# A change to a kernel

A Trainium2 kernel in raw Bass. Each change is traced through the code before it is run; then its result is given, and at the end why.

## The inputs

From the reference program:

~~~python
kernel_name = 'mk_adaln_d1_jaxref_r4_dd7f69'
_drawn_inputs = setup_inputs
def setup_inputs(seed: int=0):
    np.random.seed(seed)
    _w = jnp.asarray
    def _L0_attn_setup():
        import jax, jax.numpy as jnp
        import numpy as np
        BH = 32
        BW = 32
        key = jax.random.key(seed)
        k1, k2, k3, k4 = jax.random.split(key, 4)
        B, S, K, N = (2, 512, 1024, 1024)
        data = jax.random.normal(k1, (B, S, K), dtype=jnp.float32)
        weight = jax.random.normal(k2, (N, K), dtype=jnp.float32) * 0.02
        bias = jax.random.normal(k3, (N,), dtype=jnp.float32) * 0.02
        Nb, Kb = (N // BH, K // BW)
        block_on = jax.random.uniform(k4, (Nb, Kb)) < 0.3
        mask = jnp.repeat(jnp.repeat(block_on, BH, axis=0), BW, axis=1).astype(jnp.int32)
        return {'data': data, 'mask': mask, 'weight': weight, 'bias': bias}
    _L0_attn_in = _L0_attn_setup()
    def _L0_ffn_setup():
        import jax, jax.numpy as jnp
        import numpy as np
        D_MODEL = 1024
        D_FF = 2752
        def _dequant_matmul(x, w_int, s):
            w = w_int.astype(jnp.float32) * s
            return x @ w.T
        key = jax.random.key(seed)
        ks = jax.random.split(key, 7)
        x = jax.random.normal(ks[0], (4, 512, D_MODEL), dtype=jnp.float32)
        gate_w = jax.random.randint(ks[1], (D_FF, D_MODEL), -128, 128, dtype=jnp.int32)
        up_w = jax.random.randint(ks[2], (D_FF, D_MODEL), -128, 128, dtype=jnp.int32)
        down_w = jax.random.randint(ks[3], (D_MODEL, D_FF), -128, 128, dtype=jnp.int32)
        gate_s = jax.random.uniform(ks[4], (D_FF, 1), dtype=jnp.float32) * 0.01
        up_s = jax.random.uniform(ks[5], (D_FF, 1), dtype=jnp.float32) * 0.01
        down_s = jax.random.uniform(ks[6], (D_MODEL, 1), dtype=jnp.float32) * 0.01
        return {'x': x, 'gate_w': gate_w, 'gate_s': gate_s, 'up_w': up_w, 'up_s': up_s, 'down_w': down_w, 'down_s': down_s}
    _L0_ffn_in = _L0_ffn_setup()
    _L0_c = _w((lambda *s: np.random.randn(*s).astype(np.float32) * 0.05)(1, 1024))
    _L0_wmod = _w((lambda *s: np.random.randn(*s).astype(np.float32) * 0.05)(1024, 6 * 1024) * 1024 ** (-0.5))
    _d = {'L0_attn_data': _L0_attn_in['data'], 'L0_attn_mask': _L0_attn_in['mask'], 'L0_attn_weight': _L0_attn_in['weight'], 'L0_attn_bias': _L0_attn_in['bias'], 'L0_ffn_gate_w': _L0_ffn_in['gate_w'], 'L0_ffn_gate_s': _L0_ffn_in['gate_s'], 'L0_ffn_up_w': _L0_ffn_in['up_w'], 'L0_ffn_up_s': _L0_ffn_in['up_s'], 'L0_ffn_down_w': _L0_ffn_in['down_w'], 'L0_ffn_down_s': _L0_ffn_in['down_s'], 'L0_c': _L0_c, 'L0_wmod': _L0_wmod}
    _x0 = _d['L0_attn_data']
    _d['L0_attn_data'] = jax.random.normal(jax.random.fold_in(jax.random.key(seed), 1), (1, 2048, 1024), dtype=_x0.dtype)
    del _x0
    return _d
def setup_inputs(seed=0):
    import zlib
    import numpy as np
    out = dict(_drawn_inputs(seed))
    spreads = {}
    factors = {'L0_attn_bias': 7.937}
    for name, (base, spread) in spreads.items():
        noise = np.random.default_rng([zlib.crc32(name.encode()), seed]).standard_normal(out[name].shape)
        drawn = base * np.exp(spread * noise) if base else spread * noise
        out[name] = jnp.asarray(drawn.astype(out[name].dtype))
    for name, factor in factors.items():
        out[name] = (out[name] * factor).astype(out[name].dtype)
    return out
~~~

## The kernel

This version passes the check below. Parts that the changes do not touch are left out, as marked.

~~~python
from contextlib import ExitStack
import concourse.bass as bass
from concourse import mybir
F32 = mybir.dt.float32
F16 = mybir.dt.float16
I32 = mybir.dt.int32
ALU = mybir.AluOpType
ACT = mybir.ActivationFunctionType
AXX = mybir.AxisListType.X
P = 128
EPS = 1e-5
GATE_FLOOR = 0.25
def adaln_kernel(nc, data, mask, weight, bias, gate_w, gate_s, up_w, up_s, down_w, down_s, c_in, wmod, out):
    T, D = data.shape[1], data.shape[2]
# ... lines 15 to 19 left out
    NT = T // P
    H = 512
    FT = F // P
# ... lines 23 to 25 left out
    assert FL == P // 2 and NF % 2 == 0 and D == 2 * H and KA == KT * Q
    BT = H // P
    NB = T // H
# ... lines 29 to 33 left out
    LO = 2048.0
# ... lines 35 to 37 left out
    x1_d = nc.dram_tensor("x1_scratch", (NT, P, D), F32).ap()
    h_d = nc.dram_tensor("h_scratch", (NT, P, 2 * D), F16).ap()
    h_blk = h_d.rearrange("(b t) p e -> b p t e", t=BT)
# ... lines 41 to 47 left out
    with ExitStack() as ctx:
        ctx.enter_context(nc.allow_non_contiguous_dma(reason="the scales of the weights, once, 22 KB"))
        def sem(name):
            return ctx.enter_context(nc.semaphore(name))
        wgu = ctx.enter_context(nc.sbuf_tensor("wgu", [P, FT * 2 * D + D], F16))
        wgu_u = wgu[:, :].rearrange("p (u e) -> p u e", e=D)
        gbs = ctx.enter_context(nc.sbuf_tensor("gbs", [P, D], F32))
# ... lines 55 to 76 left out
        NS = 3
        stg = [carve(0, 4 * D, I32) for _ in range(NS)]
        trn = [carve(0, 4 * D, I32) for _ in range(NS)]
        h2 = carve(1, 2 * 2 * H * NF, F16).rearrange("p (s c t) -> p s c t", s=2, c=NF)
        wd = carve(1, 2 * NF * D, F16).rearrange("p (c d) -> p c d", c=NF)
        hT_in = carve(1, 2 * 2 * D * BT, F16).rearrange("p (t e) -> p t e", t=BT)
        hT = hT_in.rearrange("p t (s c k) -> p s c t k", s=2, c=KT)
        stage1 = top[1]
        io = [carve(1, 4 * H) for _ in range(4)]
        tmp = carve(1, 4 * H)
# ... lines 87 to 92 left out
        silu = carve(1, 4 * H)
# ... lines 94 to 97 left out
        PIECE = KT * H
        mp = [pre[:, 8192 + PIECE * k:8192 + PIECE * (k + 1)] for k in range(NM)]
        mp.append(pre[:, 8192 - PIECE:8192])
        mp += [work[:, (NF * s + 4) * H // 2:(NF * s + 4) * H // 2 + PIECE] for s in range(2)]
# ... lines 102 to 106 left out
        acc = [acc_a, hf, acc_a, hf, acc_a, gbs[:, :]]
# ... lines 108 to 132 left out
        pA = ctx.enter_context(nc.psum_tensor("pA", [P, 4, H], F32))
        pB = ctx.enter_context(nc.psum_tensor("pB", [P, 4, H], F32))
        z1T, z2T = pB[:, 0:2, :], pB[:, 2:4, :]
        colp = pB[:, 2, 0:2 * KT]
        colp2 = pA[:, 1, 0:2 * KT]
        sump = [bank[:, 0:QB * KT] for bank in (pA[:, 2], pA[:, 3], pA[:, 1], pB[:, 3])]
        rowp = [pB[:, 2:4, :].rearrange("p h n -> p (h n)"),
                pB[:, 0:2, :].rearrange("p h n -> p (h n)")]
# ... lines 141 to 149 left out
        piece_scaled = sem("piece_scaled")
# ... lines 151 to 162 left out
        gb_ready = sem("gb_ready")
# ... lines 164 to 175 left out
        xg_ready = sem("xg_ready")
# ... lines 177 to 184 left out
        unit_loaded = [sem(f"unit_loaded{k}") for k in range(NS)]
        unit_turned = sem("unit_turned")
# ... lines 187 to 190 left out
        ht_loaded = sem("ht_loaded")
# ... lines 192 to 195 left out
        down_done = sem("down_done")
        down_read = sem("down_read")
        tmp_ready = sem("tmp_ready")
        scaled = sem("scaled")
        res_ready = sem("res_ready")
        x1_loaded = [sem(f"x1_loaded{k}") for k in range(4)]
# ... lines 202 to 209 stand in the diff
        assert GU % 2 == 0 and (ND - 1) % GU == 0
        def dn_unit(j, i):
            return GU // FC * j + i // FC, i % FC
        primed = (h2_done, res_ready, dn_turned, dn_cast, down_read)
        PRIMED = 1
        NCONST = 12
        block = ctx.enter_context(nc.Block())
        class Tile:
            def __init__(self, j, o):
                self.j, self.o = j, o
                self.n, self.half, self.par = 2 * j + o, j + o // 2, o % 2
            def __add__(self, d):
                return Tile(self.j, self.o + d)
        LAST = NT - 1
        FIRST_LOOPED, PAIRS = 5, (NT - 8) // 2
        def static(t, lo, hi):
            return not isinstance(t.n, int) or lo <= t.n <= hi
        def each_tile(eng, step, first=0):
            for i in range(first, FIRST_LOOPED):
                step(Tile(0, i))
            with eng.Fori(0, PAIRS) as j:
                step(Tile(j, FIRST_LOOPED))
                step(Tile(j, FIRST_LOOPED + 1))
            for i in range(FIRST_LOOPED + 2 * PAIRS, NT + 1):
                step(Tile(0, i))
        def units(t):
            if static(t, 2, LAST):
# ... lines 237 to 244 stand in the diff
            return {0: [], 1: [], 2: [], 3: [Tile(0, 0)], 4: [Tile(0, 1), Tile(0, 2)]}.get(t.n if isinstance(t.n, int) else None, [t + (-2)])
        def mask_quarter(eng, q):
            w = wst[q % 2].rearrange("p (b i) -> p b i", i=Q)
            bits = msum[q].rearrange("p (b o) -> p b o", o=1).to_broadcast([P, QB * KT, Q])
            eng.tensor_tensor(w, w, bits, ALU.mult).then_inc(w_masked[q % 2], 1)
        def halves_of(v, h, src):
            if v in (2, 5):
                return [(acc[v][:, h * H:(h + 1) * H], src)]
# ... lines 253 to 255 left out
        def wait_summed(eng, m):
            if m in DVE_SUMMED:
                eng.wait_ge(dve_summed, DVE_SUMMED[m])
            else:
                eng.wait_ge(pool_summed, POOL_SUMMED[m])
        @block.sync
        def _(sp):
            def load_x(t):
                sp.dma_start(xt[t.par], x_v[t.n]).then_inc(x_loaded[t.par], 16)
            def load_piece(m):
                if NM <= m < 3 * NM:
                    wait_summed(sp, m - NM)
                elif m == 3 * NM:
# ... lines 269 to 276 stand in the diff
                    for a in range(A):
                        rows = slice(Q * a, Q * (a + 1))
                        if isinstance(c, int) and c == FT:
                            for gg in range(2):
                                sp.dma_start(dst[rows, 2 * gg:2 * gg + 2], gu_l[gg][a]).then_inc(unit_loaded[s], 16)
                        else:
                            sp.dma_start(dst[rows], gu_v[g][c, a]).then_inc(unit_loaded[s], 16)
# ... lines 284 to 297 left out
            load_x(Tile(0, 0))
            load_piece(0)
            load_piece(1)
            load_x(Tile(0, 1))
# ... lines 302 to 310 left out
            for i in range(2):
                sp.wait_ge(x_copied, i + 1)
                sp.wait_ge(z_done[0], i + 1)
                load_x(Tile(0, i + 2))
            for m in range(6, 10):
                load_piece(m)
            def step(t):
                if static(t, 1, LAST - 3):
                    sp.wait_ge(z_done[0], t.n + 2)
                    sp.wait_ge(xg_ready, t.n + 2)
# ... lines 321 to 334 stand in the diff
            load_piece(11)
            sp.wait_ge(t_done[0], NT)
            sp.dma_start(ds, down_s.rearrange("n o -> o n").to_broadcast([P, D])).then_inc(ds_loaded, 16)
            sp.wait_ge(unit_cast, NU)
            def load_dn(j, i):
                dq, fq = dn_unit(j, i)
                if not isinstance(j, int) or j or i >= 2:
                    sp.wait_ge(dn_turned, GU * j + i - 1 + PRIMED)
# ... lines 343 to 345 left out
            with sp.Fori(0, ND // GU) as j:
                for i in range(GU):
                    load_dn(j, i)
            sp.wait_ge(dn_turned, ND - 1 + PRIMED)
# ... lines 350 to 352 left out
            sp.wait_ge(dn_cast, ND + PRIMED)
            G = 2 * BT
            def load_x1(b, g):
                if not isinstance(b, int) or b or g >= 4:
                    sp.wait_ge(res_stored[g % 4], 32 * b + 16 * (g // 4))
                sp.dma_start(io[g % 4], x1_d[BT * b + g // 2, :, (g % 2) * H:(g % 2 + 1) * H])\
                  .then_inc(x1_loaded[g % 4], 16)
            def store_block(b, last):
                for k in range(2):
                    sp.wait_ge(x1_stored[k], 16 * NT // 2)
                for g in range(4):
                    load_x1(b, g)
                if not last:
# ... lines 366 to 372 stand in the diff
                      .then_inc(res_stored[g % 4], 16)
                    if g < 4:
                        load_x1(b, g + 4)
            store_block(0, False)
            with sp.Fori(1, NB - 1) as b:
                store_block(b, False)
            store_block(NB - 1, True)
            for k in range(4):
                sp.wait_ge(res_stored[k], 16 * (2 * NT // 4))
        @block.gpsimd
        def _(pool):
# ... lines 384 to 397 left out
            for k, s in enumerate(primed):
                pool.memset(spare[:, k:k + 1], 0.0).then_inc(s, PRIMED)
# ... lines 400 to 405 left out
            def rstd_of(L, n):
                pool.wait_ge(mv_done[L], n + 1)
                pool.tensor_tensor(ve[L], mv[L][:, 1:2], eps, ALU.add).then_inc(ve_done[L], 1)
                pool.wait_ge(ve_done[L], n + 1)
                pool.tensor_tensor(rstd[L], ve[L], mhalf, ALU.pow).then_inc(rstd_done[L], 1)
            def add_bias(t):
                pool.wait_ge(x_loaded[t.par], 16 * t.half + 16)
                pool.tensor_tensor(xg[t.par], xt[t.par], gab, ALU.add).then_inc(xg_ready, 1)
            rstd_of(0, 0)
            pool.tensor_copy(xg[0], xt[0]).then_inc(x_copied, 1)
# ... lines 416 to 422 stand in the diff
                n = KT // 2
                while n > 1:
                    link(pool.tensor_tensor(w[:, 0:n], w[:, 0:n], w[:, n:2 * n], ALU.add))
                    n //= 2
# ... lines 427 to 432 stand in the diff
                mask_quarter(pool, q)
            def lo_part(r):
                pool.wait_ge(hi_ready, r.n + 1)
                pool.tensor_tensor(hs[r.par][:, 1, :], hf, hs[r.par][:, 0, :], ALU.subtract).then_inc(lo_ready, 1)
                pool.wait_ge(lo_ready, r.n + 1)
                pool.dma_start(h_d[r.n], hs[r.par].rearrange("p s e -> p (s e)")).then_inc(h_stored[r.par], 16)
            def step(t):
                tile = t.n if isinstance(t.n, int) else None
                if tile == 3:
                    pool.wait_ge(bounds_in, 4)
                    pool.partition_all_reduce(bma, bmx, P, bass.bass_isa.ReduceOp.max).then_inc(bounds_out, 1)
                if static(t, 0, LAST - 2):
                    rstd_of(0, t.n + 2)
                if tile in (1, 2):
                    sum_right(tile + 2)
                if tile == 0:
                    pool.wait_ge(ga_ready, 1)
                    pool.wait_ge(x_copied, 2)
                    for i in range(2):
                        pool.tensor_tensor(xg[i], xg[i], gab, ALU.add).then_inc(xg_ready, 1)
                for r in trailing(t):
                    lo_part(r)
                if static(t, 0, LAST):
                    rstd_of(1, t.n)
                    pool.wait_ge(x1_ready, t.n + 1)
                if static(t, 0, LAST - 2):
                    add_bias(t + 2)
                if static(t, 0, LAST):
# ... lines 461 to 476 stand in the diff
            act.wait_ge(c_loaded, 16)
            act.activation(csil, cvec, ACT.Silu).then_inc(silu_c_done, 1)
            def scale_right(v):
                m = 2 * v + 1
                act.wait_ge(piece_loaded[SLOT[m]], PIECE_COUNT[m])
                w = mp[SLOT[m]].rearrange("p (t n) -> p t n", t=KT)
                for t in range(KT):
                    last = act.activation(w[:, t], w[:, t], ACT.Copy, scale=csil[:, t:t + 1])
# ... lines 485 to 490 stand in the diff
            act.wait_ge(cols1_ready, 2)
            def shift_scale(dst, src, L):
                for c in range(KT):
                    last = act.activation(dst[:, c, :], src[:, c, :], ACT.Identity,
                                          scale=colm[:, (2 * L + 1) * KT + c:(2 * L + 1) * KT + c + 1],
                                          bias=colm[:, 2 * L * KT + c:2 * L * KT + c + 1])
# ... lines 497 to 500 left out
            def turn_out(t):
                act.wait_ge(t_done[0], t.n + 1)
                if static(t, 2, NT):
                    act.wait_ge(attn_done, t.n - 1)
                shift_scale(hT1[t.par], z1T_c, 0).then_inc(hT1_ready, 1)
            turn_out(Tile(0, 0))
            act.dma_start(gab, bias.rearrange("(o n) -> o n", o=1).to_broadcast([P, D])).then_inc(bias_loaded, 16)
            for s_in, s_col, r in ((gate_s, sgs, 0), (up_s, sus, P // 2)):
                for a in range(A):
# ... lines 510 to 517 stand in the diff
                act.wait_ge(t_done[1], r.n + 1)
                if static(r, 1, NT):
                    act.wait_ge(lo_ready, r.n)
                shift_scale(hf_c, z2T_c, 1).then_inc(hf_ready, 1)
                act.wait_ge(hf_ready, r.n + 1)
                if static(r, 2, NT):
                    act.wait_ge(h_stored[r.par], 16 * r.half)
                act.activation(hs[r.par][:, 0, :], hf, ACT.Copy).then_inc(hi_ready, 1)
            def step(t):
                tile = t.n if isinstance(t.n, int) else None
                if static(t, 0, LAST - 1):
                    turn_out(t + 1)
                if tile in (1, 2):
                    scale_right(tile + 2)
                if tile == 2:
# ... lines 533 to 541 stand in the diff
                    second_input(Tile(0, 2))
                    wait_summed(act, 9)
                    cast_units(t)
                else:
# ... lines 546 to 551 stand in the diff
                act.wait_ge(h2_done, n + PRIMED)
                act.activation(silu, pA[:, 2 * k, :], ACT.Silu, scale=sgs[:, bass.ds(c, 1)]).then_inc(silu_done, 1)
                act.wait_ge(h2_done, n + 1 + PRIMED)
                act.activation(h2[:, 0, c, :], pA[:, 2 * k + 1, :], ACT.Copy, scale=1.0 / LO).then_inc(h2hi_done, 1)
            def last_tile_out(n):
                k, lo_h, up_h = 2 * ((NF - 1) % 2), slice(0, FL), slice(FL, P)
                act.wait_ge(gu_done, n + 1)
                act.wait_ge(h2_done, n + PRIMED)
                act.activation(silu[up_h], pA[lo_h, k, :], ACT.Silu, scale=sgs[lo_h, FT:NF]).then_inc(silu_done, 1)
                act.wait_ge(h2_done, n + 1 + PRIMED)
                act.activation(h2[lo_h, 0, FT, :], pA[up_h, k, :], ACT.Copy, scale=1.0 / LO)
                act.activation(h2[up_h, 0, FT, :], pA[up_h, k, :], ACT.Copy, scale=1.0 / LO).then_inc(h2hi_done, 1)
            def dn_out(j, i):
                dq, fq = dn_unit(j, i)
                act.wait_ge(dn_turned, GU * j + i + 1 + PRIMED)
                dst = wd[:, CF * fq:CF * (fq + 1), bass.ds(P * dq, P)]
                act.activation(dst, dtrn.rearrange("p (c d) -> p c d", c=CF), ACT.Copy).then_inc(dn_cast, 1)
            def last_dn_out():
                act.wait_ge(dn_turned, ND + PRIMED)
                act.activation(wd[0:FL, FT, :], dlast_trn[0:FL, :], ACT.Copy)
                act.activation(wd[FL:P, FT, :], dlast_trn[FL:P, :], ACT.Copy, scale=1.0 / LO).then_inc(dn_cast, 1)
            def out_half(q, k):
                act.wait_ge(down_done, q + 1)
                act.wait_ge(res_ready, q + PRIMED)
                act.activation(tmp, pB[:, 2 * k, :], ACT.Copy).then_inc(tmp_ready, 1)
            def down_out(b):
                with act.Fori(0, BT) as ts:
                    for k in range(2):
                        out_half(2 * BT * b + 2 * ts + k, k)
            tile_out(0, 0, 0)
            second_input(Tile(0, LAST))
            tile_out(1, 1, 1)
            for k in range(2):
                act.wait_ge(x1_stored[k], 16 * NT // 2)
                act.wait_ge(h_stored[k], 16 * NT // 2)
            act.wait_ge(gb_ready, 1)
            with act.Fori(0, ND // GU) as j:
                i = 0
                for k, count in enumerate(UNITS_AFTER):
                    tile_out(4 * j + 2 + k, 4 * j + 2 + k, k % 2)
                    for _ in range(count):
                        dn_out(j, i)
# ... lines 594 to 601 stand in the diff
                with act.Fori(0, FT // 2) as j:
                    for k in range(2):
                        tile_out(NF * b + 2 * j + k, 2 * j + k, k)
                tile_out(NF * b + FT - 1, FT - 1, 0)
                last_tile_out(NF * b + FT)
                down_out(b)
        @block.tensor
        def _(pe):
            def transpose(L, t):
# ... lines 611 to 613 left out
                if static(t, 1, NT):
# ... lines 615 to 618 left out
            def attend(t, h, ks=range(KT)):
                if h == 0:
                    pe.wait_ge(hT1_ready, t.n + 1)
                    if static(t, 2, NT):
                        pe.wait_ge(pair_free, t.n - 1)
                for c in ks:
                    last = pe.matmul(pA[:, 2 * t.par + h, :], hT1[t.par][:, c, :], wT[:, c, h * H:(h + 1) * H],
# ... lines 626 to 634 left out
            def gate_row(v, dst):
                for h in range(2):
                    wait_summed(pe, 2 * v + h)
                for h in range(2):
                    last = pe.matmul(dst[:, h * H:(h + 1) * H], two.to_broadcast([P, P]), acc[v][:, h * H:(h + 1) * H],
# ... lines 640 to 645 left out
            transpose(0, Tile(0, 0))
# ... lines 647 to 652 left out
            attend(Tile(0, 0), 0, range(KT // 2))
            mask_total_of(2)
            mask_total_of(3)
            transpose(0, Tile(0, 1))
            attend(Tile(0, 0), 0, range(KT // 2, KT))
            attend(Tile(0, 1), 0)
            for k in range(2):
                pe.wait_ge(w_turned[k], 2)
            attend(Tile(0, 0), 1)
            gate_row(2, rowp[0])
            transpose(0, Tile(0, 2))
            attend(Tile(0, 1), 1)
            def step(t):
                tile = t.n if isinstance(t.n, int) else None
                if static(t, 0, LAST):
                    attend(t, 0)
                if static(t, 0, LAST - 1):
                    transpose(0, t + 1)
                if tile == 4:
                    transpose(1, Tile(0, 1))
# ... lines 673 to 676 left out
                if static(t, 0, LAST):
                    attend(t, 1)
                if tile == 3:
                    pe.wait_ge(pair_free, 3)
                    for v in (3, 4):
                        columns(v, colp2[:, KT * (v - 3):KT * (v - 2)])
                if tile == 4:
# ... lines 684 to 690 stand in the diff
                        for s in range(2):
                            last = pe.matmul(pA[:, 2 * k + g, :], wgu_u[:, 2 * c + g, P * kc:P * (kc + 1)], hT[:, s, kc],
                                             start=(kc == 0 and s == 0), stop=(kc == KT - 1 and s == 1))
                last.then_inc(gu_done, 1)
            def last_gate_up(n):
                pe.wait_ge(pair_free, NT + n - 1)
# ... lines 697 to 701 left out
            def down(b, ts, k):
                q = 2 * BT * b + 2 * ts + k
                pe.wait_ge(pair_free, NT + NF * b + FT)
                for c in range(FT):
                    for s in range(2):
                        pe.matmul(pB[:, 2 * k + s, :], h2[:, s, c, bass.ds(P * ts, P)], wd[:, c, k * H:(k + 1) * H],
                                  start=(c == 0), stop=(c == FT - 1 and s == 1))
                pe.wait_ge(pair_free, NT + NF * b + NF)
                pe.matmul(pB[:, 2 * k, :], h2[:, 0, FT, bass.ds(P * ts, P)], wd[:, FT, k * H:(k + 1) * H],
                          start=False, stop=True).then_inc(down_done, 1)
                pe.wait_ge(down_read, q + PRIMED)
            def ffn_block(b, first):
                pe.wait_ge(unit_cast, NU)
                if first:
# ... lines 716 to 723 stand in the diff
                last_gate_up(NF * b + FT)
                pe.wait_ge(hf_ready, NT)
                pe.wait_ge(gb_ready, 1)
                pe.wait_ge(dn_cast, ND + PRIMED)
                with pe.Fori(0, BT) as ts:
                    for k in range(2):
                        down(b, ts, k)
            ffn_block(0, True)
            with pe.Fori(1, NB) as b:
                ffn_block(b, False)
        @block.vector
        def _(dve):
# ... lines 736 to 741 left out
            def stats(L, n, src):
                for h in range(2):
                    dve.bn_stats(bnst[L][:, 6 * h:6 * h + 6], src[:, h * H:(h + 1) * H])
                dve.drain()
                dve.bn_aggr(mv[L], bnst[L]).then_inc(mv_done[L], 1)
            def normalise(L, t):
                z, src = ((z1, xt[t.par]), (z2, x1[t.par]))[L]
                dve.wait_ge(rstd_done[L], t.n + 1)
                if static(t, 1, NT):
                    dve.wait_ge(t_done[L], t.n)
                dve.tensor_scalar(z.rearrange("p (c a i) -> p a c i", c=KT, a=A),
                                  src.rearrange("p (a c i) -> p a c i", c=KT, a=A),
                                  mv[L][:, 0:1], rstd[L], ALU.subtract, ALU.mult).then_inc(z_done[L], 1)
# ... lines 755 to 758 left out
            def residual(t):
                dve.wait_ge(attn_done, t.n + 1)
                if static(t, 2, NT):
                    dve.wait_ge(x1_stored[t.par], 16 * t.half)
                ps = pA[:, 2 * t.par:2 * t.par + 2, :].rearrange("p h n -> p (h n)")
                dve.tensor_tensor(x1[t.par], ps, ga, ALU.mult).then_inc(pair_free, 1)
                dve.wait_ge(pair_free, t.n + 1)
                dve.wait_ge(xg_ready, t.n + 1)
# ... lines 767 to 774 stand in the diff
                        dve.wait_ge(unit_cast, u - NS + 1)
                    dve.transpose(trn[s].rearrange("p (c b i) -> p c b i", c=KT, b=A),
                                  stg[s].rearrange("p (b c i) -> p c b i", b=A, c=KT)).then_inc(unit_turned, 1)
            def clamp_gate(dst, tmp_row, src):
                link(dve.tensor_scalar(tmp_row, src, 0.0, -0.5, ALU.is_ge, ALU.add))
                link(dve.tensor_scalar(dst.bitcast(I32), src.bitcast(I32), 0x7FFFFFFF, None, ALU.bitwise_and))
                link(dve.scalar_tensor_tensor(out=dst, in0=dst, scalar=2 * GATE_FLOOR, in1=tmp_row,
                                              op0=ALU.max, op1=ALU.mult))
            def sum_half(v, h):
                m = 2 * v + h
                dve.wait_ge(piece_loaded[SLOT[m]], PIECE_COUNT[m])
                if v in (2, 3, 4):
                    dve.wait_ge(acc_used, v - 1)
                w = mp[SLOT[m]].rearrange("p (t n) -> p t n", t=KT)
                link(*[dve.tensor_scalar(dst, src, csil[:, 0:1], None, ALU.mult) for dst, src in halves_of(v, h, w[:, 0])])
                for t in range(1, KT):
                    sums = [dve.scalar_tensor_tensor(out=dst, in0=src, scalar=csil[:, t:t + 1], in1=dst,
                                                     op0=ALU.mult, op1=ALU.add) for dst, src in halves_of(v, h, w[:, t])]
                    if t < KT - 1:
                        link(*sums)
                for i in sums:
                    i.then_inc(dve_summed, 1)
            def mask_sums(q):
                dve.wait_ge(m_loaded[q % 2], A * 16 * (q // 2 + 1))
                dve.tensor_reduce(msum[q], mst[q % 2].rearrange("p (b i) -> p b i", i=Q), AXX, ALU.add)\
                   .then_inc(mask_summed, 1)
            dve.wait_ge(consts_set, NCONST)
            norm1(Tile(0, 0))
# ... lines 803 to 810 stand in the diff
            def turn_quarter(q):
                dve.wait_ge(w_masked[q % 2], q // 2 + 1)
                dve.transpose(wT[:, :, QB * Q * q:QB * Q * (q + 1)].rearrange("p c (b i) -> p c b i", i=Q),
                              wst[q % 2].rearrange("p (b c i) -> p c b i", b=QB, c=KT)).then_inc(w_turned[q % 2], 1)
            for pair in range(NQ // 2):
                even, odd = 2 * pair, 2 * pair + 1
# ... lines 817 to 825 left out
            for h in range(2):
                sum_half(2, h)
            def gate_a():
# ... lines 829 to 831 left out
                dve.tensor_tensor(gab, gab, ga, ALU.mult).then_inc(ga_ready, 1)
                dve.wait_ge(ga_ready, 1)
            def scales():
                dve.wait_ge(acc_used, 5)
                dve.wait_ge(scales_loaded, 16 * 2 * (A + 1))
                s_b, one_cb = colm[:, 2 * KT:3 * KT], colm[:, 3 * KT:4 * KT]
                link(dve.tensor_copy(s_b, colp2[:, 0:KT]))
                dve.tensor_scalar(one_cb, colp2[:, KT:2 * KT], 1.0, None, ALU.add).then_inc(cols2_copied, 1)
                dve.wait_ge(cols2_copied, 1)
                for k, v in enumerate((one_cb, s_b, sgs, sus)):
                    m = mag[:, 0:v.shape[1]]
                    link(dve.scalar_tensor_tensor(out=m, in0=v, scalar=-1.0, in1=v, op0=ALU.mult, op1=ALU.max))
                    dve.tensor_reduce(bmx[:, k:k + 1], m, AXX, ALU.max).then_inc(bounds_in, 1)
                    dve.wait_ge(bounds_in, k + 1)
                dve.wait_ge(bounds_out, 1)
                b1, g1, p1, s1, i1, b2, u2, p2, s2, i2 = (sc[:, k:k + 1] for k in range(10))
                def power(bound, p, s, inv):
                    link(dve.tensor_scalar(bound, bound, 2.0 ** -60, 2.0 ** 60, ALU.max, ALU.min))
                    link(dve.tensor_scalar(p.bitcast(I32), bound.bitcast(I32), 0x7F800000, None, ALU.bitwise_and))
                    link(dve.tensor_scalar(s.bitcast(I32), p.bitcast(I32), -1.0, float((2 * 127 + 14) << 23),
                                           ALU.mult, ALU.add))
                    link(dve.tensor_scalar(inv, p, 2.0 ** -14, None, ALU.mult))
                link(dve.tensor_scalar(b1, bma[:, 0:1], bma[:, 1:2], float(D) ** 0.5, ALU.add, ALU.mult))
                link(dve.tensor_scalar(g1, b1, float(D) ** 0.5 * W_MAX, None, ALU.mult))
                power(b1, p1, s1, i1)
                link(dve.tensor_scalar(u2, g1, bma[:, 3:4], None, ALU.mult))
                link(dve.tensor_scalar(b2, g1, bma[:, 2:3], u2, ALU.mult, ALU.mult))
                power(b2, p2, s2, i2)
                link(dve.tensor_scalar(s2, s2, LO, None, ALU.mult))
                link(dve.tensor_scalar(sgs, sgs, i1, None, ALU.mult))
                link(dve.tensor_scalar(sus, sus, i1, s2, ALU.mult, ALU.mult))
                dve.tensor_scalar(one_cb, one_cb, s1, None, ALU.mult).then_inc(cols2_ready, 1)
                dve.tensor_scalar(s_b, s_b, s1, None, ALU.mult).then_inc(cols2_ready, 1)
            def gate_b():
                dve.wait_ge(acc_used, 6)
                clamp_gate(gbs[:, :], sgn, rowp[1])
                dve.wait_ge(ds_loaded, 16)
                dve.scalar_tensor_tensor(out=gbs[:, :], in0=gbs[:, :], scalar=sc[:, 9:10], in1=ds,
                                         op0=ALU.mult, op1=ALU.mult).then_inc(gb_ready, 1)
# ... lines 871 to 891 stand in the diff
            each_tile(dve, step)
            def tile_out(n, c, k):
                dve.wait_ge(silu_done, n + 1)
                up = pA[:, 2 * k + 1, :]
                dve.scalar_tensor_tensor(out=up, in0=up, scalar=sus[:, bass.ds(c, 1)], in1=silu, op0=ALU.mult, op1=ALU.mult)\
                   .then_inc(h2_done, 1)
                dve.wait_ge(h2_done, n + 1 + PRIMED)
                dve.wait_ge(h2hi_done, n + 1)
                dve.scalar_tensor_tensor(out=h2[:, 1, c, :], in0=h2[:, 0, c, :], scalar=-LO, in1=up,
                                         op0=ALU.mult, op1=ALU.add).then_inc(pair_free, 1)
            def last_tile_out(n):
# ... lines 903 to 905 left out
                dve.scalar_tensor_tensor(out=up, in0=up, scalar=sus[up_h, FT:NF], in1=silu[up_h], op0=ALU.mult,
                                         op1=ALU.mult).then_inc(h2_done, 1)
                dve.wait_ge(h2_done, n + 1 + PRIMED)
                dve.wait_ge(h2hi_done, n + 1)
                dve.scalar_tensor_tensor(out=h2[up_h, 0, FT, :], in0=h2[up_h, 0, FT, :], scalar=-LO, in1=up,
                                         op0=ALU.mult, op1=ALU.add).then_inc(pair_free, 1)
            def turn_dn(j, i):
                v = GU * j + i
                dve.wait_ge(dn_loaded[i % 2], A * 16 * (GU // 2 * j + i // 2 + 1))
                dve.wait_ge(dn_cast, v + PRIMED)
# ... lines 916 to 926 stand in the diff
            tile_out(1, 1, 1)
            gate_b()
            with dve.Fori(0, ND // GU) as j:
                i = 0
                for k, count in enumerate(UNITS_AFTER):
                    tile_out(4 * j + 2 + k, 4 * j + 2 + k, k % 2)
                    for _ in range(count):
                        turn_dn(j, i)
# ... lines 935 to 944 stand in the diff
                with dve.Fori(0, FT // 2) as j:
                    for k in range(2):
                        tile_out(NF * b + 2 * j + k, 2 * j + k, k)
                tile_out(NF * b + FT - 1, FT - 1, 0)
                last_tile_out(NF * b + FT)
                down_out(b)
# ... lines 951 to 967 left out
~~~

## The check

Each version is built for the chip and then run in the instruction-level simulator with its race detector on. The run must end, and the outputs must be finite and agree with the reference within bounds. A version can fail by a data race, a semaphore race, a deadlock, NaN or inf, wrong values, a read of memory that it has not written, or a refusal by the build. The simulator fills memory that was never written with NaN and refuses most reads of bytes that still belong to an earlier tile.

## Change 1, to the kernel above

~~~diff
--- before.py
+++ after.py
@@ -202,8 +202,8 @@
         res_stored = [sem(f"res_stored{k}") for k in range(4)]
         SLOT = [0, 1, 2] * 3 + [3, 4, 5]
         PIECE_COUNT = [16 * (m // NM + 1) for m in range(3 * NM)] + [16] * 3
-        DVE_SUMMED = {0: 2, 2: 4, 3: 6, 4: 7, 5: 8, 6: 10, 8: 12, 10: 13, 11: 14}
-        POOL_SUMMED = {1: 2, 7: 4, 9: 6}
+        DVE_SUMMED = {0: 2, 2: 4, 4: 5, 5: 6, 6: 8, 8: 10, 10: 11, 11: 12}
+        POOL_SUMMED = {1: 2, 3: 4, 7: 6, 9: 8}
         UNIT_INC = 16 * A
         ND = FC * (D // P) + 1
         GU = sum(UNITS_AFTER)
@@ -237,8 +237,7 @@
                 for s in range(NS):
                     r = NS * (t.o - 2) + s
                     yield s, 2 * NS * t.j + r, NS * t.j + r // 2, r % 2
-            if not static(t, 0, LAST - 1) and static(t, 0, LAST):
-                yield 0, NS * (NT - 2), FT, 0
+        LAST_UNIT = [(0, 2 * FT, FT, 0)]
         NU = 2 * FT + 1
         assert NS * (NT - 2) == 2 * FT
         def trailing(t):
@@ -269,8 +268,8 @@
                     sp.wait_ge(mask_summed, NQ)
                 dst = mp[SLOT[m]].rearrange("p (t n) -> p t n", t=KT)
                 sp.dma_start(dst, mod_v[:, :, m * H:(m + 1) * H]).then_inc(piece_loaded[SLOT[m]], 16)
-            def load_units(t):
-                for s, u, c, g in units(t):
+            def load_units(t, todo=None):
+                for s, u, c, g in todo or units(t):
                     if static(t, 3, NT):
                         sp.wait_ge(unit_turned, u - NS + 1)
                     dst = stg[s].rearrange("p (b k) -> p b k", b=A)
@@ -321,14 +320,20 @@
                     load_x(t + 3)
                 if static(t, 1, LAST - 1):
                     load_units(t + 1)
+                if isinstance(t.n, int) and t.n == LAST:
+                    load_units(t, LAST_UNIT)
             each_tile(sp, step, 1)
-            def load_h(b):
-                sp.dma_start(hT_in, h_blk[b].rearrange("p t e -> p t e")).then_inc(ht_loaded, 16)
-            sp.wait_ge(unit_turned, NU)
-            sp.wait_ge(xg_ready, NT)
+            def load_h(b, ts):
+                for t in ts:
+                    sp.dma_start(hT_in[:, t], h_blk[b, :, t]).then_inc(ht_loaded, 16)
             for k in range(2):
                 sp.wait_ge(h_stored[k], 16 * (BT // 2))
-            load_h(0)
+            sp.wait_ge(xg_ready, NT)
+            load_h(0, [0])
+            sp.wait_ge(unit_turned, NU - 1)
+            load_h(0, [2, 3])
+            sp.wait_ge(unit_turned, NU)
+            load_h(0, [1])
             sp.wait_ge(attn_done, NT)
             sp.wait_ge(z_done[0], NT)
             load_piece(10)
@@ -366,7 +371,7 @@
                     sp.wait_ge(gu_done, NF * b + NF)
                     for k in range(2):
                         sp.wait_ge(h_stored[k], 16 * NT // 2)
-                    load_h(b + 1)
+                    load_h(b + 1, range(BT))
                 for g in range(G):
                     sp.wait_ge(res_ready, G * b + g + 1 + PRIMED)
                     sp.dma_start(out_v[BT * b + g // 2, :, (g % 2) * H:(g % 2 + 1) * H], io[g % 4])\
@@ -416,7 +421,7 @@
             rstd_of(0, 1)
             pool.tensor_copy(xg[1], xt[1]).then_inc(x_copied, 1)
             def sum_right(v):
-                pool.wait_ge(piece_scaled, {0: 1, 3: 2, 4: 3}[v])
+                pool.wait_ge(piece_scaled, {0: 1, 1: 2, 3: 3, 4: 4}[v])
                 if v in (3, 4):
                     pool.wait_ge(acc_used, v - 1)
                 w = mp[SLOT[2 * v + 1]].rearrange("p (t n) -> p t n", t=KT)
@@ -427,6 +432,7 @@
                 for (dst, a), (_, b) in zip(halves_of(v, 1, w[:, 0]), halves_of(v, 1, w[:, 1])):
                     pool.tensor_tensor(dst, a, b, ALU.add).then_inc(pool_summed, 1)
             sum_right(0)
+            sum_right(1)
             for q in range(0, NQ, 2):
                 pool.wait_ge(mask_bits, q + 1)
                 pool.wait_ge(w_loaded[0], A * 16 * (q // 2 + 1))
@@ -461,16 +467,6 @@
                     pool.dma_start(x1_d[t.n], x1[t.par]).then_inc(x1_stored[t.par], 16)
             each_tile(pool, step)
             lo_part(Tile(0, LAST))
-            def finish(q, k, loaded):
-                pool.wait_ge(down_read, q + 1 + PRIMED)
-                pool.tensor_tensor(tmp, tmp, gbs[:, (k % 2) * H:(k % 2 + 1) * H], ALU.mult).then_inc(scaled, 1)
-                pool.wait_ge(scaled, q + 1)
-                pool.wait_ge(x1_loaded[k], loaded)
-                pool.tensor_tensor(io[k], tmp, io[k], ALU.add).then_inc(res_ready, 1)
-            pool.wait_ge(gb_ready, 1)
-            with pool.Fori(0, 2 * NB) as r:
-                for k in range(4):
-                    finish(4 * r + k, k, 16 * r + 16)
         @block.scalar
         def _(act):
             act.wait_ge(consts_set, NCONST)
@@ -485,6 +481,7 @@
                 last.then_inc(piece_scaled, 1)
             act.wait_ge(silu_c_done, 1)
             scale_right(0)
+            scale_right(1)
             act.wait_ge(acc_used, 2)
             act.activation(colm[:, 0:KT], colp[:, 0:KT], ACT.Copy).then_inc(cols1_ready, 1)
             act.activation(colm[:, KT:2 * KT], colp[:, KT:2 * KT], ACT.Copy, bias=1.0).then_inc(cols1_ready, 1)
@@ -510,8 +507,8 @@
                     src = s_in[FA * a:FA * (a + 1), :].rearrange("(c i) o -> i (c o)", i=Q)
                     act.dma_start(s_col[Q * a:Q * (a + 1), 0:FT], src).then_inc(scales_loaded, 16)
                 act.dma_start(s_col[r:r + FL, FT:NF], s_in[FT * P:F, :]).then_inc(scales_loaded, 16)
-            def cast_units(t):
-                for s, u, c, g in units(t):
+            def cast_units(t, todo=None):
+                for s, u, c, g in todo or units(t):
                     act.wait_ge(unit_turned, u + 1)
                     act.activation(wgu_u[:, 2 * c + g, :], trn[s], ACT.Copy).then_inc(unit_cast, 1)
             def second_input(r):
@@ -533,9 +530,9 @@
                     for k in range(2):
                         act.wait_ge(w_turned[k], NQ // 2)
                 elif tile == 3:
-                    cast_units(Tile(0, 2))
                     act.wait_ge(cols2_ready, 2)
                     second_input(Tile(0, 0))
+                    cast_units(Tile(0, 2))
                 elif tile == 4:
                     second_input(Tile(0, 1))
                     cast_units(Tile(0, 3))
@@ -546,6 +543,8 @@
                     cast_units(t)
                     for r in trailing(t):
                         second_input(r)
+                    if tile == LAST:
+                        cast_units(t, LAST_UNIT)
             each_tile(act, step)
             def tile_out(n, c, k):
                 act.wait_ge(gu_done, n + 1)
@@ -594,8 +593,8 @@
                         i += 1
             for c in range(4 * (ND // GU) + 2, FT - 1):
                 tile_out(c, c, c % 2)
+            last_dn_out()
             tile_out(FT - 1, FT - 1, 0)
-            last_dn_out()
             last_tile_out(FT)
             down_out(0)
             with act.Fori(1, NB) as b:
@@ -684,7 +683,7 @@
                     transpose(1, Tile(0, 2))
             each_tile(pe, step, 2)
             def gate_up(b, n, c, k):
-                pe.wait_ge(ht_loaded, 16 * b + 16)
+                pe.wait_ge(ht_loaded, 16 * BT * b + 16 * BT)
                 pe.wait_ge(pair_free, NT + n - 1)
                 for g in range(2):
                     for kc in range(KT):
@@ -716,8 +715,10 @@
                     gate_up(b, 0, 0, 0)
                     transpose(1, Tile(0, LAST))
                     gate_up(b, 1, 1, 1)
+                    gate_up(b, 2, 2, 0)
                     gate_row(5, rowp[1])
-                with pe.Fori(1 if first else 0, FT // 2) as j:
+                    gate_up(b, 3, 3, 1)
+                with pe.Fori(2 if first else 0, FT // 2) as j:
                     for k in range(2):
                         gate_up(b, NF * b + 2 * j + k, 2 * j + k, k)
                 gate_up(b, NF * b + FT - 1, FT - 1, 0)
@@ -767,8 +768,8 @@
                 dve.tensor_tensor(x1[t.par], x1[t.par], xg[t.par], ALU.add).then_inc(x1_ready, 1)
                 dve.wait_ge(x1_ready, t.n + 1)
                 stats(1, t.n, x1[t.par])
-            def turn_units(t):
-                for s, u, c, g in units(t):
+            def turn_units(t, todo=None):
+                for s, u, c, g in todo or units(t):
                     dve.wait_ge(unit_loaded[s], UNIT_INC * (t.n - 1) if not (isinstance(c, int) and c == FT)
                                 else UNIT_INC * (NT - 2) + 2 * UNIT_INC)
                     if static(t, 3, NT):
@@ -803,8 +804,7 @@
             dve.wait_ge(silu_c_done, 1)
             sum_half(0, 0)
             norm1(Tile(0, 1))
-            for h in range(2):
-                sum_half(1, h)
+            sum_half(1, 0)
             def mask_of(q):
                 dve.wait_ge(mask_total, q + 1)
                 dve.tensor_scalar(msum[q], sump[q], 0.0, None, ALU.is_gt).then_inc(mask_bits, 1)
@@ -871,21 +871,24 @@
             def step(t):
                 tile = t.n if isinstance(t.n, int) else None
                 late_units = tile in (2, 3, 4)
-                if tile == 3:
-                    scales()
                 if not late_units:
                     turn_units(t)
                 if static(t, 0, LAST - 2):
                     norm1(t + 2)
+                if tile == 3:
+                    scales()
+                    turn_units(Tile(0, 2))
                 if tile == 0:
                     gate_a()
                 if tile == 2:
                     sum_half(4, 0)
                 if static(t, 1, NT):
                     normalise(1, t + (-1))
+                if tile == LAST:
+                    turn_units(t, LAST_UNIT)
                 if static(t, 0, LAST):
                     residual(t)
-                if late_units:
+                if tile in (3, 4):
                     turn_units(t)
                 if tile == 1:
                     sum_half(3, 0)
@@ -916,11 +919,17 @@
                 dve.transpose(dtrn.rearrange("p (c b i) -> p c b i", c=CF, b=A),
                               dstg[i % 2].rearrange("p (b c i) -> p c b i", b=A, c=CF)).then_inc(dn_turned, 1)
             def down_out(b):
-                with dve.Fori(0, BT) as ts:
-                    for k in range(2):
-                        dve.wait_ge(tmp_ready, 2 * BT * b + 2 * ts + k + 1)
-                        dve.scalar_tensor_tensor(out=tmp, in0=pB[:, 2 * k + 1, :], scalar=1.0 / LO, in1=tmp,
+                with dve.Fori(0, BT // 2) as r:
+                    for k in range(4):
+                        q = 2 * BT * b + 4 * r + k
+                        dve.wait_ge(tmp_ready, q + 1)
+                        dve.scalar_tensor_tensor(out=tmp, in0=pB[:, 2 * (k % 2) + 1, :], scalar=1.0 / LO, in1=tmp,
                                                  op0=ALU.mult, op1=ALU.add).then_inc(down_read, 1)
+                        dve.wait_ge(down_read, q + 1 + PRIMED)
+                        dve.tensor_tensor(tmp, tmp, gbs[:, (k % 2) * H:(k % 2 + 1) * H], ALU.mult).then_inc(scaled, 1)
+                        dve.wait_ge(scaled, q + 1)
+                        dve.wait_ge(x1_loaded[k], 32 * b + 16 * r + 16)
+                        dve.tensor_tensor(io[k], tmp, io[k], ALU.add).then_inc(res_ready, 1)
             sum_half(5, 0)
             tile_out(0, 0, 0)
             sum_half(5, 1)
@@ -935,10 +944,10 @@
                         i += 1
             for c in range(4 * (ND // GU) + 2, FT - 1):
                 tile_out(c, c, c % 2)
-            tile_out(FT - 1, FT - 1, 0)
             dve.wait_ge(dn_loaded[0], A * 16 * (ND // 2 + 1))
             dve.wait_ge(dn_cast, ND - 1 + PRIMED)
             dve.transpose(dlast_trn, dlast).then_inc(dn_turned, 1)
+            tile_out(FT - 1, FT - 1, 0)
             last_tile_out(FT)
             down_out(0)
             with dve.Fori(1, NB) as b:
~~~

### Trace

1. The hunks, in order.
 - `DVE_SUMMED`/`POOL_SUMMED`: piece 3 moves from DVE to Pool.
 - `units`: the ragged unit leaves the generator and becomes `LAST_UNIT = [(0, 2 * FT, FT, 0)]`.
 - `load_units`, `cast_units` and `turn_units` take `todo`. SP, ACT and DVE handle `LAST_UNIT` at tile LAST.
 - `load_h` is split into per-tile DMAs on `ht_loaded`, and the first loads get separate waits.
 - `load_h(b + 1, range(BT))` for later blocks.
 - `sum_right(1)` on Pool and `scale_right(1)` on ACT, with `piece_scaled` values renumbered.
 - `finish` leaves Pool, and its work goes into the DVE's `down_out` (`tmp`, `gbs`, `io`, `scaled`, `res_ready`).
 - ACT tile 3: `cast_units(Tile(0, 2))` moves after `second_input`.
 - `last_dn_out` and `dlast_trn` move ahead of `tile_out(FT - 1, ...)` on ACT and DVE.
 - PE: the `ht_loaded` threshold changes, and `gate_up` 2 and 3 are peeled around `gate_row(5)`.
 - DVE prologue: `sum_half(1, 1)` is dropped.
 - DVE `step`: `scales()` moves after `norm1(t + 2)`, and the units of tile 2 turn in tile 3.

2. Sizes used below: T=2048 gives NT=16 and LAST=15. D=1024 gives KT=8. F=2752 gives FT=21 and NF=22. H=512 gives BT=4 and NB=4. NS=3 and NU=43.

3. Piece counts. DVE increments run m=0:2, 2:4, 4:5, 5:6, 6:8, 8:10, 10:11, 11:12, with v=2 and v=5 giving one each by `if v in (2, 5)`. Pool runs 1:2, 3:4, 7:6, 9:8. Both match the issue order on their engines. `piece_scaled` is raised by `scale_right` in the order 0, 1, 3, 4, so `{0: 1, 1: 2, 3: 3, 4: 4}` holds. Piece 3 sits in slot 0, where ACT waits for `PIECE_COUNT[3]` = 32. `load_piece(6)` reuses slot 0 after `wait_summed(sp, 3)`, now Pool's 4. These counts agree.

4. Could Pool's early `sum_right(1)` block the masks for ever? It needs `scale_right(1)`, then piece 3, whose load waits only for `wait_summed(sp, 0)`, satisfied by the DVE's `sum_half(0, 0)`. The earlier DVE order also held `mask_of` until piece 3 had come. No cycle appears here.

5. The ragged unit: u=42, slot 0. SP at tile 15 waits `unit_turned` >= 40, so unit 39 has left `stg[0]`. DVE waits `unit_loaded[0]` >= UNIT_INC*14 + 2*UNIT_INC, and `unit_cast` >= 40. ACT casts units 39 to 41 earlier in the same step, before its own `LAST_UNIT`. The chain moves forward.

6. `ht_loaded`: four DMAs of 16 per block. PE waits 64b+64, the full total, so partial completions cannot satisfy it. The Trainium skill's DMA page says only a full count shows that all the data has landed, and this wait has that form. The map of `hT_in` over the earlier carve rests on omitted lines. The three waits do cover `stg` turned up to 42 and then 43.

7. DVE `step`, first trips. The order is now
 `if not late_units: turn_units(t)`, then
 `if static(t, 0, LAST - 2): norm1(t + 2)`, then
 `if tile == 3: scales(); turn_units(Tile(0, 2))`.
 At tile 0 DVE runs `norm1(2)`, at tile 1 `norm1(3)`, at tile 2 `norm1(4)`, and at tile 3 `norm1(5)` ahead of `scales()`.

8. What does `norm1(5)` need? The printed `normalise(0, t)` holds
 `dve.wait_ge(rstd_done[L], t.n + 1)`,
 so t.n=5 asks for `rstd_done[0]` >= 6. The body of `norm1` is in omitted lines. `normalise` with L=0 is the printed writer of `z1`, raising `z_done[0]`, and no printed call with L=0 appears elsewhere in the DVE program. `stats` gives `mv_done[0]`, the only thing Pool needs to form rstd. `norm1` is therefore the place where L=0 tiles are normalised.

9. Who raises `rstd_done[0]` to 6? On Pool, `rstd_of(0, 0)` and `rstd_of(0, 1)` come first, giving 2. Then `step` calls `rstd_of(0, t.n + 2)`: tile 0 gives 3, tile 1 gives 4, tile 2 gives 5, tile 3 gives 6. The sixth increment is thus in Pool's tile 3.

10. What stands ahead of it on Pool? The unchanged lines read
 `if tile == 3:`
 `pool.wait_ge(bounds_in, 4)`
 `pool.partition_all_reduce(...).then_inc(bounds_out, 1)`
 and only afterwards
 `if static(t, 0, LAST - 2): rstd_of(0, t.n + 2)`.
 Pool stops at `bounds_in` >= 4 before forming rstd of tile 5.

11. Who raises `bounds_in`? Only the loop inside `scales()`:
 `dve.tensor_reduce(bmx[:, k:k + 1], m, AXX, ALU.max).then_inc(bounds_in, 1)`, four trips. `scales()` now sits behind `norm1(5)` on the DVE stream. Before the change it came first in tile 3, so four increments arrived, Pool reduced, `bounds_out` released DVE, Pool formed rstd 5, and `norm1(5)` passed.

12. Could another engine break the loop? DVE waits for `rstd_done[0]`=6 holding value 5. Pool waits for `bounds_in`=4 holding value 0. Neither semaphore has another writer in the printed lines, and the `primed` list holds neither. A sequencer takes its own stream in order, so DVE cannot go past the wait to `scales()`. The cycle is DVE `normalise(0, 5)` -> Pool `rstd_of(0, 5)` -> Pool `bounds_in` -> DVE `scales()`. It depends on no timing.

13. The remaining places, briefly. `gate_up` 2 waits `pair_free` >= 17, from `tile_out(0)`. `gate_row(5)` waits for sums 10 and 11, issued before `gate_b`. `gate_up` 3 waits for 18, from `tile_out(1)`. The peeled loop starts at j=2, so n=4. In `down_out`, q=8b+4r+k, and the `x1_loaded[k]` threshold 32b+16r+16 equals two loads per slot per block. `tmp` is rewritten by ACT only after `res_ready` >= q+PRIMED, which the DVE raises last. `last_dn_out` waits `dn_turned` >= ND+PRIMED, and the DVE issues that transpose before `tile_out(FT - 1)`, the matching order.

14. Weighing: steps 3 to 6 and 13 leave no other fault in the printed lines. Steps 7 to 12 give a circular wait between DVE and Pool at tile 3, met on every schedule and well before any output is stored. The forecast is a run that stops making progress there. The one unseen link is the body of `norm1`, fixed strongly by its callers and by `normalise`.

Verdict before the run: it deadlocks (chance of passing: 3 in 100).

### Result

The version deadlocked.

~~~text
DeadlockException: Deadlock detected!
simulate(): machine quiescent with 11 timeline(s) still parked — deadlock:
  Core 0: DVE waits for PL, PL waits for DVE.
  The program has branches, so an instruction said to be still to come may never run.
  Core 0: DVE is stuck at I-4060 (EventSemaphore, just before kernel.py:753): rstd_done0 (Sem142) is 5 and must be >= 6. PL I-849 (TensorTensor, kernel.py:415) would add 1, but comes 3 instructions after I-845, where PL is stuck; 4 more instructions would add to it.
  Core 0: PL is stuck at I-845 (PartitionAllReduce, kernel.py:449): bounds_in (Sem132) is 0 and must be >= 4. DVE I-4070 (TensorReduce, kernel.py:844) would add 1, but comes 6 instructions after I-4060, where DVE is stuck; 3 more instructions would add to it.
  Core 0: SP is stuck at I-134 (DMACopy, kernel.py:282): unit_turned (Sem164) is 0 and must be >= 1. DVE I-4118 (StreamTranspose, kernel.py:777) would add 1, but comes 31 instructions after I-4060, where DVE is stuck; 24 more instructions would add to it.
  Core 0: PE is stuck at I-1969 (EventSemaphore, just before kernel.py:616): z_done0 (Sem144) is 5 and must be >= 6. DVE I-4061 (TensorScalarPtr, kernel.py:753) would add 1, but
~~~

## Trying a fix

Steps 8 to 12 found this. DVE at I-4060 needs `rstd_done0` 6 against 5; PL at I-845 needs `bounds_in` 4 against 0. The moved `scales()` set it off. Pool must issue `rstd_of(0, 5)` before its reduction, which keeps the DVE's new order.

~~~diff
--- before.py
+++ after.py
@@ -445,9 +445,9 @@
             def step(t):
                 tile = t.n if isinstance(t.n, int) else None
+                if static(t, 0, LAST - 2):
+                    rstd_of(0, t.n + 2)
                 if tile == 3:
                     pool.wait_ge(bounds_in, 4)
                     pool.partition_all_reduce(bma, bmx, P, bass.bass_isa.ReduceOp.max).then_inc(bounds_out, 1)
-                if static(t, 0, LAST - 2):
-                    rstd_of(0, t.n + 2)
                 if tile in (1, 2):
                     sum_right(tile + 2)
~~~

Pool now forms the sixth `rstd_done[0]` from statistics that likely sit inside `norm1(5)`; DVE then reaches `scales()`, and Pool's reduction answers it before `lo_part` needs ACT. No count changes. The later waits on `cols2_ready`, `unit_turned` and `unit_cast` move forward in the printed order. The main risk is a fault hidden until now in the split `load_h`, whose first DMAs overlay memory carved in left-out lines. Passing is more likely than not. Chance of passing: 77 in 100.

The patched version passed the check.

The run confirms that the patch cures the deadlock in the simulator (it was not run on a chip). Only the order of Pool's own stream changes: its tile 3 reduction now follows `rstd_of(0, 5)`, and no part of the change is given up. The forecast guessed at left-out lines for the body of `norm1` and for the overlay under `load_h`. The hidden fault in the split `load_h` that it feared did not show, but no run tested the split loads alone.

## Why change 1 failed

The deciding rule comes from the code and the message: each stream stops at its wait, and each awaited increment lies behind the other's wait. In the starting kernel `scales()` opened tile 3, so its four increments reached Pool before the DVE asked for the rstd of tile 5. The Trainium skill's page on hangs names unsatisfiable waits as a cause, so a chip would hang too (not run).

The trace in hindsight. The forecast before the first run was right, and for the real cause; steps 8 to 12 decided it and hold. Step 8 took the body of `norm1` from omitted lines by inference; the message bears it out, with the DVE stuck just before the `tensor_scalar` of `normalise`. Step 6 left the place of `hT_in` to omitted lines; the failing run never got that far, and the patched version passed with those loads unchanged.

To carry over. When a block that raises a semaphore for another engine is moved behind a wait on its own engine, list the streams of the other engines in order. Check that the increment for that wait does not stand, directly or through further engines, behind a wait for what the moved block raises.
